# A change to a kernel

A Trainium2 kernel in raw Bass. Each change is traced through the code before it is run; then its result is given, and at the end why.

## The inputs

The reference program's inputs, by name, type and shape:

~~~text
L0_attn_x: float32 [8, 256, 128]
L0_attn_Wq: float32 [8, 128, 128]
L0_attn_bq: float32 [8, 128]
L0_attn_Wk: float32 [8, 128, 128]
L0_attn_bk: float32 [8, 128]
L0_attn_Wv: float32 [8, 128, 128]
L0_attn_bv: float32 [8, 128]
L0_attn_Wo: float32 [8, 128, 128]
L0_attn_bo: float32 [8, 128]
L0_attn_ln1_s: float32 [8, 128]
L0_attn_ln1_b: float32 [8, 128]
L0_attn_Wf1: float32 [8, 128, 512]
L0_attn_bf1: float32 [8, 512]
L0_attn_Wf2: float32 [8, 512, 128]
L0_attn_bf2: float32 [8, 128]
L0_attn_ln2_s: float32 [8, 128]
L0_attn_ln2_b: float32 [8, 128]
L0_ffn_router_w: float32 [128, 8]
L0_ffn_gate_w: float32 [8, 128, 128]
L0_ffn_up_w: float32 [8, 128, 128]
L0_ffn_down_w: float32 [8, 128, 128]
L0_ffn_shared_gate_w: float32 [128, 256]
L0_ffn_shared_up_w: float32 [128, 256]
L0_ffn_shared_down_w: float32 [256, 128]
L0_c: float32 [8, 128]
L0_wmod: float32 [128, 768]
~~~

## The kernel

This version passes the check below. Parts that the changes do not touch are left out, as marked.

~~~python
import math
from contextlib import ExitStack
import concourse.bass as bass
from concourse import mybir
ALU = mybir.AluOpType
ACT = mybir.ActivationFunctionType
F32 = mybir.dt.float32
F32R = mybir.dt.float32r
BF16 = mybir.dt.bfloat16
AX_X = mybir.AxisListType.X
P = 128
NB, L, D = 8, 256, 128
LAYERS, F = 8, 512
E = 8
G = 512
CH = NB * L // G
HB = G // L
T = G // P
FJ = F // P
NI = LAYERS * CH
SHARED = 2
U = SHARED + E
FIRST = 2
EPS_LN, EPS_Z, EPS_MOD = 1e-6, 1e-6, 1e-5
LN_SET = "natural_log_exp_and_others"
def adaln_block(nc, x, w_qkv, w_o, w_f1, w_f2, v_a, v_bo, v_ln1, v_bf1, v_bf2, v_ln2, c_t, w_mod,
                w_router, w_unit, ident_in, select_in, lower_in, out):
    with ExitStack() as ctx:
        def sb(name, shape, dt=F32):
            return ctx.enter_context(nc.sbuf_tensor(name, shape, dt))
        def sem(name):
            return ctx.enter_context(nc.semaphore(name))
        ident = sb("ident", [P, P])
        wqkv = sb("wqkv", [P, 3 * P])
        wo = sb("wo", [P, P])
        wf1 = sb("wf1", [P, F])
        wf2 = sb("wf2", [P, FJ, P])
        va = sb("va", [P, 3])
        vbo = sb("vbo", [P, 1])
# ... lines 40 to 42 left out
        vln2 = sb("vln2", [P, 2])
        x0 = sb("x0", [P, CH, T, D])
        xs = [sb(f"xs{c}", [P, G]) for c in range(CH)]
        x2 = [sb(f"x2_{c}", [P, G]) for c in range(CH)]
        vt = [sb(f"vt{c}", [P, G]) for c in range(CH)]
        ek, eq = sb("ek", [P, G]), sb("eq", [P, G])
        mk, mq = sb("mk", [P, G]), sb("mq", [P, G])
        kk, qk, kv_full = sb("kk", [P, G]), sb("qk", [P, G]), sb("kv_full", [P, G])
        lden, dd = sb("lden", [P, G]), sb("dd", [P, G])
        bk1, elu_q_sb, kpos = sb("bk1", [P, 1]), sb("elu_q_sb", [P, G]), sb("kpos", [P, HB])
        ksum, kvsum, rk = sb("ksum", [P, HB]), sb("kvsum", [P, HB]), sb("rk", [P, HB])
        nck = sb("nck", [P, HB])
        g1, y1, g2, y2 = sb("g1", [P, G]), sb("y1", [P, G]), sb("g2", [P, G]), sb("y2", [P, G])
# ... lines 56 to 63 left out
        c_eps, c_lneps, c_half = sb("c_eps", [P, 1]), sb("c_lneps", [P, 1]), sb("c_half", [P, T])
# ... lines 65 to 71 left out
        wr = sb("wr", [P, E])
        wu = sb("wu", [P, U, 3, P])
        wu_hi, wu_lo = sb("wu_hi", [P, U, 3, P], F32R), sb("wu_lo", [P, U, 3, P], F32R)
        h_hi = [sb(f"h_hi{i}", [P, G], F32R) for i in range(2)]
        h_lo = [sb(f"h_lo{i}", [P, G], F32R) for i in range(2)]
        sel32, sel = sb("sel32", [3 * E, E * P]), sb("sel", [P, E * P], F32R)
        lower = sb("lower", [P, E * E])
        zf = sb("zf", [P, G])
# ... lines 80 to 84 left out
        rank, comb, comb2 = sb("rank", [P, T, E]), sb("comb", [P, T, E]), sb("comb2", [P, T, E])
        cs = sb("cs", [P, T, 2, E])
        cst = [sb(f"cst{i}", [P, G], F32R) for i in range(2)]
        sg = [sb(f"sg{i}", [P, G]) for i in range(2)]
        su = [sb(f"su{i}", [P, G]) for i in range(2)]
        sc = [sb(f"sc{i}", [P, G]) for i in range(3)]
        sc_hi = [sb(f"sc_hi{i}", [P, G], F32R) for i in range(2)]
        sc_lo = [sb(f"sc_lo{i}", [P, G], F32R) for i in range(2)]
        yf = sb("yf", [P, G])
        ot = [sb(f"ot{i}", [P, T, D]) for i in range(2)]
        bank = [ctx.enter_context(nc.psum_tensor(f"bank{i}", [P, G], F32)) for i in range(8)]
        ps_k, ps_q, ps_v, ps_f0, ps_f1, ps_b, ps_d, ps_y = bank
        ps_ff = [ps_f0, ps_f1, ps_y, ps_k]
        gate_bank, up_bank = [ps_k, ps_f1], [ps_b, ps_f0]
        def gates(i):
            return gate_bank[i % 2] if i else ps_v
        ld = {k: sem(f"ld_{k}") for k in ("const", "mod", "moe", "wqkv", "va", "wo", "vbo", "vln1",
                                          "wf1", "vbf1", "wf2", "vbf2", "vln2")}
        ld["x0"] = [sem(f"ld_x0_{c}") for c in range(CH)]
        consts_set, padded = sem("consts_set"), sem("padded")
        silu_c, mod_mm, mod_copied, mod_done = sem("silu_c"), sem("mod_mm"), sem("mod_copied"), sem("mod_done")
        ga_parts = sem("ga_parts")
        k_mm, q_mm, v_mm = sem("k_mm"), sem("q_mm"), sem("v_mm")
        ek_ready, eq_ready = sem("ek_ready"), sem("eq_ready")
        bk1_ready, elu_q, kpos_ready = sem("bk1_ready"), sem("elu_q"), sem("kpos_ready")
        mk_ready, k_ready, mq_ready, q_ready = sem("mk_ready"), sem("k_ready"), sem("mq_ready"), sem("q_ready")
        rk_ready, kv_ready, nck_ready = sem("rk_ready"), sem("kv_ready"), sem("nck_ready")
        lden_ready, dd_ready, v_ready = sem("lden_ready"), sem("dd_ready"), sem("v_ready")
        wo_mm, g1_ready, y1_ready = sem("wo_mm"), sem("g1_ready"), sem("y1_ready")
        ff1_mm, h_ready, ff2_mm, g2_ready, y2_ready = (sem("ff1_mm"), sem("h_ready"), sem("ff2_mm"),
                                                       sem("g2_ready"), sem("y2_ready"))
        x2_ready, x_ready = sem("x2_ready"), sem("x_ready")
        to_tm = {k: sem(f"to_tm{k}") for k in "BDF"}
        bn_done = {k: sem(f"bn_done{k}") for k in "IBDF"}
        agg_done = {k: sem(f"agg_done{k}") for k in "IBDF"}
        var_ready = {k: sem(f"var_ready{k}") for k in "IBDF"}
# ... lines 121 to 136 left out
        out_rows = out.rearrange("(c h p j) d -> p c h j d", c=CH, h=HB, p=P)
        def buf(k, n):
            return f"F{n % 2}" if k == "F" else f"I{n}" if k == "I" else k
        def rows_of(k, n):
            return hf[n][:].rearrange("p (t d) -> p t d", t=T) if k == "I" else xh[k][:]
        def half(ap, h):
            return ap[:, h * L:(h + 1) * L]
        def has(n):
            return not isinstance(n, int) or 0 <= n < NI
        def wait(eng, s, value):
            if not isinstance(value, int) or value > 0:
                eng.wait_ge(s, value)
        def routed(i):
            return i // U * E + max(i % U - SHARED, 0)
        def run(extra, place):
            if extra and place in extra:
                extra[place]()
        def splits(i):
            return min(max(i - FIRST, 0), CH * U - FIRST - 2)
        def unit_done(eng, i):
            if i % U >= SHARED:
                eng.wait_ge(sc_ready, routed(i) + 1)
            else:
                eng.wait_ge(su_ready, i + 1)
        def slots(eng, one_slot, extra=None):
            one_slot(0, 0, 0, extra)
            for s in range(1, CH - 1):
                one_slot(s, s % CH, s // CH)
            with eng.Fori(0, LAYERS - 1) as i:
                for j in range(CH):
                    s = CH - 1 + j
                    one_slot(i * CH + s, s % CH, i + s // CH)
            one_slot(NI - 1, CH - 1, LAYERS - 1)
        block = ctx.enter_context(nc.Block())
        @block.sync
        def _(sp):
            for c in range(CH):
                x0_rows = x0[:, c, :, :].rearrange("p (h j) d -> p h j d", h=HB)
                sp.dma_start(x0_rows, x_rows[:, c]).then_inc(ld["x0"][c], 16)
                if c == 0:
                    sp.dma_start(ident[:], ident_in).then_inc(ld["const"], 16)
            def layer_loads(l, first):
                if not first:
                    sp.wait_ge(v_mm, CH * l)
                    sp.dma_start(wqkv[:], w_qkv[l]).then_inc(ld["wqkv"], 16)
                    sp.wait_ge(kv_ready, CH * l)
                    sp.wait_ge(elu_q, CH * l)
                    sp.wait_ge(bk1_ready, l)
                    sp.dma_start(va[:], v_a[l]).then_inc(ld["va"], 16)
                if not first:
                    sp.wait_ge(wo_mm, CH * l)
                sp.dma_start(wo[:], w_o[l]).then_inc(ld["wo"], 16)
                if not first:
                    sp.wait_ge(g1_ready, CH * l)
                sp.dma_start(vbo[:], v_bo[l]).then_inc(ld["vbo"], 16)
                if not first:
                    sp.wait_ge(x2_ready, HB * CH * l)
                sp.dma_start(vln1[:], v_ln1[l]).then_inc(ld["vln1"], 16)
                if not first:
                    sp.wait_ge(ff1_mm, FJ * CH * l)
                sp.dma_start(wf1[:], w_f1[l]).then_inc(ld["wf1"], 16)
                if not first:
                    sp.wait_ge(h_ready, FJ * CH * l)
                sp.dma_start(vbf1[:], v_bf1[l]).then_inc(ld["vbf1"], 16)
                if not first:
                    sp.wait_ge(ff2_mm, CH * l)
                sp.dma_start(wf2[:], w_f2[l]).then_inc(ld["wf2"], 16)
                if not first:
                    sp.wait_ge(g2_ready, CH * l)
                sp.dma_start(vbf2[:], v_bf2[l]).then_inc(ld["vbf2"], 16)
                if not first:
                    sp.wait_ge(x_ready, CH * l + CH)
                sp.dma_start(vln2[:], v_ln2[l]).then_inc(ld["vln2"], 16)
            layer_loads(0, True)
            sp.dma_start(wr[:], w_router).then_inc(ld["moe"], 16)
            sp.dma_start(sel32[:], select_in).then_inc(ld["moe"], 16)
            sp.dma_start(lower[:], lower_in).then_inc(ld["moe"], 16)
            for u in range(U):
                sp.dma_start(wu[:, u], w_unit[:, u]).then_inc(ld["moe"], 16)
            with sp.Fori(1, LAYERS) as l:
                layer_loads(l, False)
            for c in range(CH):
                sp.wait_ge(ot_ready, c + 1)
                ot_rows = ot[c % 2][:, :, :].rearrange("p (h j) d -> p h j d", h=HB)
                sp.dma_start(out_rows[:, c], ot_rows).then_inc(stored[c % 2], 16)
            for i in range(2):
                sp.wait_ge(stored[i], 16 * CH // 2)
        MOE_LOADS = 16 * (3 + U)
        ORDER = list(range(FIRST, U)) + list(range(FIRST))
        @block.tensor
        def _(pe):
            def transposes(out_bank, src, done):
                for j in range(T):
                    t = src[:, j, :] if len(src.shape) == 3 else src[:, j * P:(j + 1) * P]
                    mm = nc.tensor.transpose(out_bank[:, j * P:(j + 1) * P], t, ident[:])
                mm.then_inc(done, 1)
# ... lines 233 to 239 left out
            def keep_awake(n, out_bank):
                for _ in range(n):
                    nc.tensor.transpose(out_bank[:, 0:P], ident[:], ident[:])
            def first_to_fm(c):
                pe.wait_ge(normed["I"], c + 1)
                transposes([ps_f0, ps_f1, ps_b, ps_d][c], rows_of("I", c), to_fm["I"])
            def rest_to_fm():
                for c in range(1, CH):
                    first_to_fm(c)
            first_to_fm(0)
            def slot(s, c, l, extra=None):
                a, b, f, d = s, s - 1, s - 2, s - 3
                if has(a):
                    pe.wait_ge(x_ready, a + 1)
                    if c == 0:
                        pe.wait_ge(ld["wqkv"], 4 * a + 16)
                    if has(a - 3):
                        pe.wait_ge(h_ready, 4 * (a - 3) + 4)
                    elif has(a - 1):
                        pe.wait_ge(k_ready, a)
                    nc.tensor.matmul(ps_k[:], wqkv[:, 0:P], xs[c][:], start=True, stop=True).then_inc(k_mm, 1)
                    if has(a - 1):
                        pe.wait_ge(elu_q, a)
                    nc.tensor.matmul(ps_q[:], wqkv[:, P:2 * P], xs[c][:], start=True, stop=True).then_inc(q_mm, 1)
                    if has(a - 1):
                        pe.wait_ge(kv_ready, a)
                    nc.tensor.matmul(half(ps_v, 0), wqkv[:, 2 * P:3 * P], half(xs[c], 0), start=True, stop=True)
                if has(f):
                    pe.wait_ge(normed["B"], f + 1)
                    transposes(ps_b, xh["B"], to_fm["B"])
                if has(a):
                    nc.tensor.matmul(half(ps_v, 1), wqkv[:, 2 * P:3 * P], half(xs[c], 1),
                                     start=True, stop=True).then_inc(v_mm, 1)
                run(extra, "start")
                def last_norm_to_tm():
                    pe.wait_ge(y2_ready, d + 1)
                    pe.wait_ge(x_ready, d + CH)
                    transposes(ps_d, y2, to_tm["D"])
                if has(d) and has(b):
                    last_norm_to_tm()
                def ff1(j):
                    if j == 0:
                        wait(pe, g2_ready, f)
                        if isinstance(f, int) and f == 0:
                            pe.wait_ge(mod_copied, 1)
                        if (c - 2) % CH == 0:
                            pe.wait_ge(ld["wf1"], 4 * f + 16)
                    if j == 3:
                        pe.wait_ge(k_ready, a + 1 if has(a) else NI)
                        if not has(a):
                            pe.wait_ge(h_ready, 4 * f)
                    if j == 0:
                        for h in range(HB):
                            pe.wait_ge(x2_ready, HB * f + h + 1)
                            mm = nc.tensor.matmul(half(ps_ff[0], h), wf1[:, 0:P], half(x2[(c - 2) % CH], h),
                                                  start=True, stop=True)
                    else:
                        mm = nc.tensor.matmul(ps_ff[j][:], wf1[:, j * P:(j + 1) * P], x2[(c - 2) % CH][:],
                                              start=True, stop=True)
                    mm.then_inc(ff1_mm, 1)
                def ff2(j):
                    if j == 0 and (c - 2) % CH == 0:
                        pe.wait_ge(ld["wf2"], 4 * f + 16)
                    pe.wait_ge(h_ready, 4 * f + j + 1)
                    mm = nc.tensor.matmul(ps_f0[:], wf2[:, j, :], hid[:, j, :], start=(j == 0), stop=(j == FJ - 1))
                    if j == FJ - 1:
                        mm.then_inc(ff2_mm, 1)
                if has(f):
                    ff1(0)
                    ff1(1)
                    ff1(2)
                    if not has(a):
                        ff1(3)
                if has(b):
                    pe.wait_ge(v_ready, b + 1)
                    if (c - 1) % CH == 0:
                        pe.wait_ge(ld["wo"], 4 * b + 16)
                    wait(pe, x2_ready, HB * b)
                    if isinstance(b, int) and b == 0:
                        pe.wait_ge(x_ready, CH)
                    nc.tensor.matmul(ps_b[:], wo[:], vt[(c - 1) % CH][:], start=True, stop=True).then_inc(wo_mm, 1)
                if has(d) and not has(b):
                    last_norm_to_tm()
                run(extra, "before ff2")
                if has(f):
                    ff2(0)
                    if has(a):
                        ff1(3)
                run(extra, "middle")
                if has(f):
                    ff2(1)
                if has(b):
                    pe.wait_ge(y1_ready, b + 1)
                    transposes(ps_b, y1, to_tm["B"])
                if has(d):
                    pe.wait_ge(normed["D"], d + 1)
                    transposes(ps_d, xh["D"], to_fm["D"])
                if has(f):
                    ff2(2)
                    ff2(3)
            slots(pe, slot, {"middle": rest_to_fm})
            last = NI - 1
# ... lines 342 to 383 left out
            def last_to_fm():
                pe.wait_ge(normed["D"], NI)
                transposes(ps_v, xh["D"], to_fm["D"])
# ... lines 387 to 455 left out
            def scores_0():
                pe.wait_ge(ld["moe"], MOE_LOADS)
                scores(0)
            def unit_0():
                gate(0)
                up(0)
# ... lines 462 to 496 left out
        def _(act):
# ... lines 498 to 504 left out
            def first_norm(c):
                act.wait_ge(to_fm["I"], c + 1)
                for h in range(HB):
                    b = c * HB + h
                    ev = nc.scalar.activation(half(xs[c], h), half([ps_f0, ps_f1, ps_b, ps_d][c], h), ACT.Identity,
                                              bias=mod[:, 0, b:b + 1], scale=m1[:, 0, b:b + 1])
                ev.then_inc(x_ready, 1)
            def rest_of_first_norm():
                for c in range(1, CH):
                    first_norm(c)
            first_norm(0)
            act.wait_ge(consts_set, 4)
            def slot(s, c, l, extra=None):
                a, b, f, d = s, s - 1, s - 2, s - 3
                if has(d):
                    act.wait_ge(ff2_mm, d + 1)
                    if (c - 3) % CH == 0:
                        act.wait_ge(ld["vbf2"], 4 * d + 16)
                    nc.scalar.activation(g2[:], ps_f0[:], ACT.Gelu_apprx_tanh, bias=vbf2[:, 0:1]).then_inc(g2_ready, 1)
                run(extra, "start")
                if (has(a) or has(b)) and not (isinstance(s, int) and s == 1):
                    nc.scalar.preload_act_table_set(LN_SET)
                if has(b):
                    act.wait_ge(q_ready, b + 1)
                    nc.scalar.activation(lden[:], qk[:], ACT.Ln, bias=c_eps[:, 0:1]).then_inc(lden_ready, 1)
                    act.wait_ge(lden_ready, b + 1)
                    nc.scalar.activation(dd[:], lden[:], ACT.Exp, bias=c_lneps[:, 0:1], scale=-1.0).then_inc(dd_ready, 1)
                if has(a):
                    act.wait_ge(k_mm, a + 1)
                    if c == 0:
                        act.wait_ge(ld["va"], 4 * a + 16)
                    nc.scalar.activation(ek[:], ps_k[:], ACT.Exp, bias=va[:, 0:1]).then_inc(ek_ready, 1)
                    act.wait_ge(q_mm, a + 1)
                    nc.scalar.activation(eq[:], ps_q[:], ACT.Exp, bias=va[:, 1:2]).then_inc(eq_ready, 1)
                for j in range(FJ):
                    if has(f):
                        act.wait_ge(ff1_mm, 4 * f + j + 1)
                        if j == 0 and (c - 2) % CH == 0:
                            act.wait_ge(ld["vbf1"], 4 * f + 16)
                        nc.scalar.activation(hid[:, j, :], ps_ff[j][:], ACT.Gelu_apprx_tanh,
                                             bias=vbf1[:, j:j + 1]).then_inc(h_ready, 1)
                    if j == 0:
                        run(extra, "after the first gelu")
                    if j == 0 and has(b):
                        act.wait_ge(wo_mm, b + 1)
                        if (c - 1) % CH == 0:
                            act.wait_ge(ld["vbo"], 4 * b + 16)
                        nc.scalar.activation(g1[:], ps_b[:], ACT.Gelu_apprx_tanh, bias=vbo[:, 0:1]).then_inc(g1_ready, 1)
                    if j == 1:
                        run(extra, "middle")
                    if j == 3:
                        run(extra, "before the last norm")
                    if j == 3 and has(d):
                        act.wait_ge(to_fm["D"], d + 1)
                        if (c - 3) % CH == 0:
                            act.wait_ge(ld["vln2"], 4 * d + 16)
                        nc.scalar.activation(xs[(c - 3) % CH][:], ps_d[:], ACT.Identity,
                                             bias=vln2[:, 1:2], scale=vln2[:, 0:1]).then_inc(x_ready, 1)
                run(extra, "end")
            slots(act, slot, {"middle": rest_of_first_norm})
            act.wait_ge(ld["moe"], MOE_LOADS)
            def second_norm(c):
                act.wait_ge(to_fm["F"], c + 1)
                for h in range(HB):
                    b = c * HB + h
                    ev = nc.scalar.activation(half(hf[c], h), half(ps_v, h), ACT.Identity,
                                              bias=mod[:, 3, b:b + 1], scale=m1[:, 1, b:b + 1])
                ev.then_inc(hf_ready, 1)
# ... lines 573 to 647 left out
        def _(pool):
# ... lines 649 to 653 left out
            nc.gpsimd.memset(c_lneps[:], math.log(EPS_Z)).then_inc(consts_set, 1)
            nc.gpsimd.memset(c_tiny[:], 1e-30).then_inc(consts_set, 1)
            pool.wait_ge(consts_set, 4)
            def rstd(k, n):
                pool.wait_ge(var_ready[k], n + 1)
                nc.gpsimd.tensor_tensor(rs[buf(k, n)][:], ve[buf(k, n)][:], c_half[:], ALU.pow).then_inc(rstd_ready[k], 1)
            for c in range(CH):
                rstd("I", c)
            def slot(s, c, l, extra=None):
                a, b, d = s, s - 1, s - 3
                if has(d):
                    pool.wait_ge(g2_ready, d + 1)
                    nc.gpsimd.tensor_tensor(y2[:], g2[:], x2[(c - 3) % CH][:], ALU.add).then_inc(y2_ready, 1)
                    rstd("D", d)
                if has(b):
                    pool.wait_ge(g1_ready, b + 1)
                    nc.gpsimd.tensor_tensor(y1[:], g1[:], xs[(c - 1) % CH][:], ALU.add).then_inc(y1_ready, 1)
                if has(a):
                    pool.wait_ge(elu_q, a + 1)
                    pool.wait_ge(k_ready, a + 1)
                    nc.gpsimd.tensor_tensor(kpos[:], ksum[:], c_tiny[:], ALU.add).then_inc(kpos_ready, 1)
                    for h in range(HB):
                        qh = nc.gpsimd.tensor_scalar(half(qk, h), half(elu_q_sb, h), 1.0, ksum[:, h:h + 1],
                                                     ALU.add, ALU.mult)
                    qh.then_inc(q_ready, 1)
                run(extra, "end")
                if has(b):
                    rstd("B", b)
            def split_weights_lo(us):
                for u in us:
                    pool.wait_ge(wu_hi_ready, ORDER.index(u) + 1)
                    nc.gpsimd.tensor_tensor(wu_lo[:, u, :, :], wu[:, u, :, :], wu_hi[:, u, :, :].bitcast(F32),
                                            ALU.subtract).then_inc(wu_lo_ready, 1)
            slots(pool, slot)
            slot(NI, 0, LAYERS, {"end": lambda: rstd("F", 0)})
            split_weights_lo(ORDER[:2])
            slot(NI + 1, 1, LAYERS)
            split_weights_lo(ORDER[2:4])
            pool.wait_ge(g2_ready, NI)
            nc.gpsimd.tensor_tensor(y2[:], g2[:], x2[CH - 1][:], ALU.add).then_inc(y2_ready, 1)
            def split_h(c):
                if c >= 2:
# ... lines 696 to 701 left out
            for i in range(FIRST, CH * U - 2):
# ... lines 703 to 713 left out
                if k >= 2:
                    pool.wait_ge(down_mm, i - 1)
                nc.gpsimd.tensor_tensor(sc_lo[k % 2][:], sc[i % 3][:], sc_hi[k % 2][:].bitcast(F32),
                                        ALU.subtract).then_inc(sc_lo_ready, 1)
                if k + 6 < U:
                    split_weights_lo(ORDER[k + 6:k + 7])
        @block.vector
        def _(dve):
            def stats(k, n, src, eps):
                q = buf(k, n)
                for j in range(T):
                    bn = nc.vector.bn_stats(st[q][:, j, :], src[:, j, :])
                bn.then_inc(bn_done[k], 1)
                dve.wait_ge(bn_done[k], n + 1)
                s_even, s_odd = st[q][:, :, 1:3], st[q][:, :, 4:6]
                nc.vector.tensor_tensor(dif[q][:], s_even[:, :, 0], s_odd[:, :, 0], ALU.subtract)
                nc.vector.scalar_tensor_tensor(out=sq[q][:], in0=s_even[:, :, 1], scalar=D * eps, in1=s_odd[:, :, 1],
                                               op0=ALU.add, op1=ALU.add).then_inc(agg_done[k], 1)
                dve.wait_ge(agg_done[k], 3 * n + 1)
                nc.vector.scalar_tensor_tensor(out=dif2[q][:], in0=dif[q][:], scalar=0.25, in1=dif[q][:],
                                               op0=ALU.mult, op1=ALU.mult).then_inc(agg_done[k], 1)
                dve.wait_ge(agg_done[k], 3 * n + 2)
                nc.vector.scalar_tensor_tensor(out=ve[q][:], in0=sq[q][:], scalar=1.0 / D, in1=dif2[q][:],
                                               op0=ALU.mult, op1=ALU.add).then_inc(var_ready[k], 1)
                nc.vector.scalar_tensor_tensor(out=mean[q][:], in0=dif[q][:], scalar=-0.5, in1=s_even[:, :, 0],
                                               op0=ALU.mult, op1=ALU.add).then_inc(agg_done[k], 1)
            def normalize(k, n, src):
                q = buf(k, n)
                dve.wait_ge(agg_done[k], 3 * n + 3)
                dve.wait_ge(rstd_ready[k], n + 1)
                for j in range(T):
                    ap = nc.vector.tensor_scalar(rows_of(k, n)[:, j, :], src[:, j, :], mean[q][:, j:j + 1], rs[q][:, j:j + 1],
                                                 ALU.subtract, ALU.mult)
                ap.then_inc(normed[k], 1)
            def tiles(ps):
                return ps[:].rearrange("p (t d) -> p t d", t=T)
# ... lines 750 to 771 left out
            def slot(s, c, l, extra=None):
                a, b, f, d = s, s - 1, s - 2, s - 3
                if has(f):
# ... lines 775 to 777 left out
                    for h in range(HB):
                        nc.vector.tensor_scalar(half(x2[(c - 2) % CH], h), half(ps_b, h), vln1[:, 0:1], vln1[:, 1:2],
                                                ALU.mult, ALU.add).then_inc(x2_ready, 1)
                if has(b):
                    dve.wait_ge(nck_ready, b + 1)
                    dve.wait_ge(dd_ready, b + 1)
                    for h in range(HB):
                        vv = nc.vector.tensor_scalar(half(vt[(c - 1) % CH], h), half(dd, h), 1.0,
                                                     nck[:, h:h + 1], ALU.subtract, ALU.mult)
                    vv.then_inc(v_ready, 1)
                run(extra, "before the last norm")
                if has(d):
                    dve.wait_ge(to_tm["D"], d + 1)
                    stats("D", d, tiles(ps_d), EPS_LN)
                if has(a):
                    if c == 0:
                        dve.wait_ge(ld["va"], 16 * l + 16)
                        nc.vector.tensor_scalar(bk1[:], va[:, 0:1], 1.0, None, ALU.add).then_inc(bk1_ready, 1)
                    dve.wait_ge(ek_ready, a + 1)
                    nc.vector.tensor_scalar(mk[:], ek[:], 1.0, None, ALU.min).then_inc(mk_ready, 1)
                    if c == 0:
                        dve.wait_ge(bk1_ready, l + 1)
                    dve.wait_ge(eq_ready, a + 1)
                    nc.vector.tensor_scalar(mq[:], eq[:], 1.0, -1.0, ALU.min, ALU.add).then_inc(mq_ready, 1)
                    dve.wait_ge(mk_ready, a + 1)
                    for h in range(HB):
                        kh = nc.vector.scalar_tensor_tensor(out=half(kk, h), in0=half(ps_k, h), scalar=bk1[:, 0:1],
                                                            in1=half(mk, h), op0=ALU.add, op1=ALU.max,
                                                            accum_out=ksum[:, h:h + 1])
                    kh.then_inc(k_ready, 1)
                run(extra, "within the last norm")
                if has(d):
                    normalize("D", d, tiles(ps_d))
                run(extra, "after the last norm")
                if has(a):
                    dve.wait_ge(mq_ready, a + 1)
                    nc.vector.scalar_tensor_tensor(out=elu_q_sb[:], in0=ps_q[:], scalar=va[:, 1:2], in1=mq[:],
                                                   op0=ALU.add, op1=ALU.max).then_inc(elu_q, 1)
# ... lines 816 to 818 left out
                if has(a):
                    dve.wait_ge(k_ready, a + 1)
                    dve.wait_ge(v_mm, a + 1)
                    for h in range(HB):
                        kv = nc.vector.scalar_tensor_tensor(out=half(kv_full, h), in0=half(ps_v, h), scalar=va[:, 2:3],
                                                            in1=half(kk, h), op0=ALU.add, op1=ALU.mult,
                                                            accum_out=kvsum[:, h:h + 1])
                    kv.then_inc(kv_ready, 1)
                    dve.wait_ge(kpos_ready, a + 1)
                    nc.vector.reciprocal(rk[:], kpos[:]).then_inc(rk_ready, 1)
                run(extra, "within the first norm")
                if has(b):
                    normalize("B", b, tiles(ps_b))
                if has(a):
                    dve.wait_ge(kv_ready, a + 1)
                    dve.wait_ge(rk_ready, a + 1)
                    nc.vector.scalar_tensor_tensor(out=nck[:], in0=kvsum[:], scalar=-1.0, in1=rk[:],
                                                   op0=ALU.mult, op1=ALU.mult).then_inc(nck_ready, 1)
            slots(dve, slot)
            STEPS = 9
            def step(n, op):
                op.then_inc(rt, 1)
                dve.wait_ge(rt, n)
            def residual(c):
                dve.wait_ge(to_tm["F"], c + 1)
                nc.vector.tensor_tensor(x0[:, c], tiles(ps_q), x0[:, c], ALU.add).then_inc(x_new, 1)
            def residual_stats(c):
                dve.wait_ge(x_new, c + 1)
                stats("F", c, x0[:, c], EPS_MOD)
            def second_norm(c):
                if c:
                    dve.wait_ge(to_fm["F"], c)
                normalize("F", c, x0[:, c])
# ... lines 852 to 854 left out
            def v4(t):
                return t[:].rearrange("p t (a b) -> p t a b", a=E)
# ... lines 857 to 922 left out
                    stats("D", NI - 1, tiles(ps_v), EPS_LN)
                if i == U + 3:
                    normalize("D", NI - 1, tiles(ps_v))
# ... lines 926 to 943 left out
def kernel(**inputs):
# ... lines 945 to 947 left out
    def w(name):
        return np.asarray(inputs[name])
    def stack(*names):
        return np.ascontiguousarray(np.stack([w(n) for n in names], axis=-1))
# ... lines 952 to 955 left out
    sg = w("L0_ffn_shared_gate_w").reshape(D, 2, P)
    su = w("L0_ffn_shared_up_w").reshape(D, 2, P)
# ... lines 958 to 983 left out
    args = [nc.dram_tensor(k, a.shape, mybir.dt.from_np(a.dtype), kind="ExternalInput").ap() for k, a in arrays.items()]
    result = nc.dram_tensor("out_0", (NB * L, D), F32, kind="ExternalOutput").ap()
# ... lines 986 to 989 left out
~~~

## The check

Each version is built for the chip and then run in the instruction-level simulator with its race detector on. The run must end, and the outputs must be finite and agree with the reference within bounds. A version can fail by a data race, a semaphore race, a deadlock, NaN or inf, wrong values, a read of memory that it has not written, or a refusal by the build. The simulator fills memory that was never written with NaN and refuses most reads of bytes that still belong to an earlier tile. The race detector takes semaphore waits and drains, with what follows from them, as order. Queue order serves between TensorE's matmuls and transposes, except in the row-tile case below; on another engine it does not order a compute instruction's write after an earlier compute instruction's read, whatever the distance. It also counts as data races, when nothing orders them, two engines on one PSUM bank and 32-partition quadrant, reads included; two matmuls from different row tiles of one tiling mode into one bank and quadrant; and two Pool instructions in which different Q7 cores both read or both write the same 16 partitions, the cores being counted from each operand's start partition. A wait on an engine's compute instruction covers its earlier compute instructions. Most reads of SBUF or PSUM bytes last written under another tensor's name are refused, padding included.

## Change 1, to the kernel above

~~~diff
--- before.py
+++ after.py
@@ -32,6 +32,7 @@
             return ctx.enter_context(nc.semaphore(name))
         ident = sb("ident", [P, P])
         wqkv = sb("wqkv", [P, 3 * P])
+        wqkv_hi, wqkv_lo = sb("wqkv_hi", [P, 3 * P], F32R), sb("wqkv_lo", [P, 3 * P], F32R)
         wo = sb("wo", [P, P])
         wf1 = sb("wf1", [P, F])
         wf2 = sb("wf2", [P, FJ, P])
@@ -43,6 +44,8 @@
         vln2 = sb("vln2", [P, 2])
         x0 = sb("x0", [P, CH, T, D])
         xs = [sb(f"xs{c}", [P, G]) for c in range(CH)]
+        xs_hi = [sb(f"xs_hi{c}", [P, G], F32R) for c in range(CH)]
+        xs_lo = [sb(f"xs_lo{c}", [P, G], F32R) for c in range(CH)]
         x2 = [sb(f"x2_{c}", [P, G]) for c in range(CH)]
         vt = [sb(f"vt{c}", [P, G]) for c in range(CH)]
         ek, eq = sb("ek", [P, G]), sb("eq", [P, G])
@@ -72,8 +75,7 @@
         wr = sb("wr", [P, E])
         wu = sb("wu", [P, U, 3, P])
         wu_hi, wu_lo = sb("wu_hi", [P, U, 3, P], F32R), sb("wu_lo", [P, U, 3, P], F32R)
-        h_hi = [sb(f"h_hi{i}", [P, G], F32R) for i in range(2)]
-        h_lo = [sb(f"h_lo{i}", [P, G], F32R) for i in range(2)]
+        h_hi, h_lo = xs_hi[:2], xs_lo[:2]
         sel32, sel = sb("sel32", [3 * E, E * P]), sb("sel", [P, E * P], F32R)
         lower = sb("lower", [P, E * E])
         zf = sb("zf", [P, G])
@@ -85,11 +87,9 @@
         rank, comb, comb2 = sb("rank", [P, T, E]), sb("comb", [P, T, E]), sb("comb2", [P, T, E])
         cs = sb("cs", [P, T, 2, E])
         cst = [sb(f"cst{i}", [P, G], F32R) for i in range(2)]
-        sg = [sb(f"sg{i}", [P, G]) for i in range(2)]
-        su = [sb(f"su{i}", [P, G]) for i in range(2)]
+        sg, su = [ek, eq], [mk, mq]
         sc = [sb(f"sc{i}", [P, G]) for i in range(3)]
-        sc_hi = [sb(f"sc_hi{i}", [P, G], F32R) for i in range(2)]
-        sc_lo = [sb(f"sc_lo{i}", [P, G], F32R) for i in range(2)]
+        sc_hi, sc_lo = xs_hi[2:], xs_lo[2:]
         yf = sb("yf", [P, G])
         ot = [sb(f"ot{i}", [P, T, D]) for i in range(2)]
         bank = [ctx.enter_context(nc.psum_tensor(f"bank{i}", [P, G], F32)) for i in range(8)]
@@ -114,6 +114,8 @@
         ff1_mm, h_ready, ff2_mm, g2_ready, y2_ready = (sem("ff1_mm"), sem("h_ready"), sem("ff2_mm"),
                                                        sem("g2_ready"), sem("y2_ready"))
         x2_ready, x_ready = sem("x2_ready"), sem("x_ready")
+        x_hi_ready, x_lo_ready = sem("x_hi_ready"), sem("x_lo_ready")
+        wq_hi_ready, wq_lo_ready = sem("wq_hi_ready"), sem("wq_lo_ready")
         to_tm = {k: sem(f"to_tm{k}") for k in "BDF"}
         bn_done = {k: sem(f"bn_done{k}") for k in "IBDF"}
         agg_done = {k: sem(f"agg_done{k}") for k in "IBDF"}
@@ -141,6 +143,10 @@
             return hf[n][:].rearrange("p (t d) -> p t d", t=T) if k == "I" else xh[k][:]
         def half(ap, h):
             return ap[:, h * L:(h + 1) * L]
+        def plain(a):
+            return isinstance(a, int) and a < CH - 1
+        def splits_next(s, c):
+            return c == CH - 1 and not (isinstance(s, int) and s == NI - 1)
         def has(n):
             return not isinstance(n, int) or 0 <= n < NI
         def wait(eng, s, value):
@@ -158,10 +164,10 @@
                 eng.wait_ge(sc_ready, routed(i) + 1)
             else:
                 eng.wait_ge(su_ready, i + 1)
-        def slots(eng, one_slot, extra=None):
-            one_slot(0, 0, 0, extra)
-            for s in range(1, CH - 1):
-                one_slot(s, s % CH, s // CH)
+        def slots(eng, one_slot, *extras):
+            extras = extras + (None,) * (CH - 1 - len(extras))
+            for s in range(CH - 1):
+                one_slot(s, s % CH, s // CH, extras[s])
             with eng.Fori(0, LAYERS - 1) as i:
                 for j in range(CH):
                     s = CH - 1 + j
@@ -177,7 +183,8 @@
                     sp.dma_start(ident[:], ident_in).then_inc(ld["const"], 16)
             def layer_loads(l, first):
                 if not first:
-                    sp.wait_ge(v_mm, CH * l)
+                    sp.wait_ge(v_mm, CH * l - 1)
+                    sp.wait_ge(wq_lo_ready, l)
                     sp.dma_start(wqkv[:], w_qkv[l]).then_inc(ld["wqkv"], 16)
                     sp.wait_ge(kv_ready, CH * l)
                     sp.wait_ge(elu_q, CH * l)
@@ -249,49 +256,75 @@
             first_to_fm(0)
             def slot(s, c, l, extra=None):
                 a, b, f, d = s, s - 1, s - 2, s - 3
+                third = {"k": 0, "v": 2 * P, "q": P}
+                def qkv_high(key, bank):
+                    w = slice(third[key], third[key] + P)
+                    if plain(a):
+                        return nc.tensor.matmul(bank[:], wqkv[:, w], xs[c][:], start=True, stop=True)
+                    nc.tensor.matmul(bank[:], wqkv_hi[:, w], xs_hi[c][:], start=True, stop=False)
+                    return nc.tensor.matmul(bank[:], wqkv_lo[:, w], xs_hi[c][:], start=False, stop=False)
+                def qkv_low(key, bank):
+                    w = slice(third[key], third[key] + P)
+                    return nc.tensor.matmul(bank[:], wqkv_hi[:, w], xs_lo[c][:], start=False, stop=True)
                 if has(a):
                     pe.wait_ge(x_ready, a + 1)
-                    if c == 0:
-                        pe.wait_ge(ld["wqkv"], 4 * a + 16)
+                    if plain(a):
+                        pe.wait_ge(ld["wqkv"], 16)
+                    else:
+                        pe.wait_ge(x_hi_ready, a - CH + 2)
+                    if not plain(a) and (c == 0 or c == CH - 1):
+                        pe.wait_ge(wq_hi_ready, l + 1)
+                        pe.wait_ge(wq_lo_ready, l + 1)
                     if has(a - 3):
                         pe.wait_ge(h_ready, 4 * (a - 3) + 4)
                     elif has(a - 1):
                         pe.wait_ge(k_ready, a)
-                    nc.tensor.matmul(ps_k[:], wqkv[:, 0:P], xs[c][:], start=True, stop=True).then_inc(k_mm, 1)
+                    km = qkv_high("k", ps_k)
+                    if plain(a):
+                        km.then_inc(k_mm, 1)
+                    if has(a - 1):
+                        pe.wait_ge(kv_ready, a)
+                    vm = qkv_high("v", ps_v)
+                    if plain(a):
+                        vm.then_inc(v_mm, 1)
                     if has(a - 1):
                         pe.wait_ge(elu_q, a)
-                    nc.tensor.matmul(ps_q[:], wqkv[:, P:2 * P], xs[c][:], start=True, stop=True).then_inc(q_mm, 1)
-                    if has(a - 1):
-                        pe.wait_ge(kv_ready, a)
-                    nc.tensor.matmul(half(ps_v, 0), wqkv[:, 2 * P:3 * P], half(xs[c], 0), start=True, stop=True)
+                    qm = qkv_high("q", ps_q)
+                    if plain(a):
+                        qm.then_inc(q_mm, 1)
                 if has(f):
                     pe.wait_ge(normed["B"], f + 1)
                     transposes(ps_b, xh["B"], to_fm["B"])
-                if has(a):
-                    nc.tensor.matmul(half(ps_v, 1), wqkv[:, 2 * P:3 * P], half(xs[c], 1),
-                                     start=True, stop=True).then_inc(v_mm, 1)
+                if has(a) and not plain(a):
+                    pe.wait_ge(x_lo_ready, a - CH + 2)
+                    qkv_low("k", ps_k).then_inc(k_mm, 1)
+                    qkv_low("q", ps_q).then_inc(q_mm, 1)
                 run(extra, "start")
                 def last_norm_to_tm():
                     pe.wait_ge(y2_ready, d + 1)
                     pe.wait_ge(x_ready, d + CH)
+                    if has(d + CH - 1) and not (isinstance(d, int) and d == 0):
+                        pe.wait_ge(x_hi_ready, d + 1)
                     transposes(ps_d, y2, to_tm["D"])
                 if has(d) and has(b):
                     last_norm_to_tm()
+                if has(a) and not plain(a):
+                    qkv_low("v", ps_v).then_inc(v_mm, 1)
                 def ff1(j):
+                    if j == 2 and (c - 2) % CH == 0:
+                        pe.wait_ge(ld["wf1"], 4 * f + 16)
+                    if j == 2 and isinstance(f, int) and f == 0:
+                        pe.wait_ge(mod_copied, 1)
                     if j == 0:
                         wait(pe, g2_ready, f)
-                        if isinstance(f, int) and f == 0:
-                            pe.wait_ge(mod_copied, 1)
-                        if (c - 2) % CH == 0:
-                            pe.wait_ge(ld["wf1"], 4 * f + 16)
                     if j == 3:
                         pe.wait_ge(k_ready, a + 1 if has(a) else NI)
                         if not has(a):
                             pe.wait_ge(h_ready, 4 * f)
-                    if j == 0:
+                    if j == 2:
                         for h in range(HB):
                             pe.wait_ge(x2_ready, HB * f + h + 1)
-                            mm = nc.tensor.matmul(half(ps_ff[0], h), wf1[:, 0:P], half(x2[(c - 2) % CH], h),
+                            mm = nc.tensor.matmul(half(ps_ff[2], h), wf1[:, 2 * P:3 * P], half(x2[(c - 2) % CH], h),
                                                   start=True, stop=True)
                     else:
                         mm = nc.tensor.matmul(ps_ff[j][:], wf1[:, j * P:(j + 1) * P], x2[(c - 2) % CH][:],
@@ -305,11 +338,8 @@
                     if j == FJ - 1:
                         mm.then_inc(ff2_mm, 1)
                 if has(f):
+                    ff1(2)
                     ff1(0)
-                    ff1(1)
-                    ff1(2)
-                    if not has(a):
-                        ff1(3)
                 if has(b):
                     pe.wait_ge(v_ready, b + 1)
                     if (c - 1) % CH == 0:
@@ -320,14 +350,13 @@
                     nc.tensor.matmul(ps_b[:], wo[:], vt[(c - 1) % CH][:], start=True, stop=True).then_inc(wo_mm, 1)
                 if has(d) and not has(b):
                     last_norm_to_tm()
+                if has(f):
+                    ff1(1)
+                    ff1(3)
                 run(extra, "before ff2")
                 if has(f):
                     ff2(0)
-                    if has(a):
-                        ff1(3)
                 run(extra, "middle")
-                if has(f):
-                    ff2(1)
                 if has(b):
                     pe.wait_ge(y1_ready, b + 1)
                     transposes(ps_b, y1, to_tm["B"])
@@ -335,6 +364,7 @@
                     pe.wait_ge(normed["D"], d + 1)
                     transposes(ps_d, xh["D"], to_fm["D"])
                 if has(f):
+                    ff2(1)
                     ff2(2)
                     ff2(3)
             slots(pe, slot, {"middle": rest_to_fm})
@@ -512,6 +542,13 @@
             def rest_of_first_norm():
                 for c in range(1, CH):
                     first_norm(c)
+            def split_qkv_hi(l):
+                act.wait_ge(ld["wqkv"], 16 * l + 16)
+                wait(act, v_mm, CH * l)
+                nc.scalar.activation(wqkv_hi[:], wqkv[:], ACT.Copy).then_inc(wq_hi_ready, 1)
+            def first_high():
+                act.wait_ge(x_ready, CH)
+                nc.scalar.activation(xs_hi[CH - 1][:], xs[CH - 1][:], ACT.Copy).then_inc(x_hi_ready, 1)
             first_norm(0)
             act.wait_ge(consts_set, 4)
             def slot(s, c, l, extra=None):
@@ -527,41 +564,50 @@
                 if has(b):
                     act.wait_ge(q_ready, b + 1)
                     nc.scalar.activation(lden[:], qk[:], ACT.Ln, bias=c_eps[:, 0:1]).then_inc(lden_ready, 1)
-                    act.wait_ge(lden_ready, b + 1)
-                    nc.scalar.activation(dd[:], lden[:], ACT.Exp, bias=c_lneps[:, 0:1], scale=-1.0).then_inc(dd_ready, 1)
                 if has(a):
                     act.wait_ge(k_mm, a + 1)
                     if c == 0:
                         act.wait_ge(ld["va"], 4 * a + 16)
                     nc.scalar.activation(ek[:], ps_k[:], ACT.Exp, bias=va[:, 0:1]).then_inc(ek_ready, 1)
+                if has(b):
+                    act.wait_ge(lden_ready, b + 1)
+                    nc.scalar.activation(dd[:], lden[:], ACT.Exp, bias=c_lneps[:, 0:1], scale=-1.0).then_inc(dd_ready, 1)
+                if has(a):
                     act.wait_ge(q_mm, a + 1)
                     nc.scalar.activation(eq[:], ps_q[:], ACT.Exp, bias=va[:, 1:2]).then_inc(eq_ready, 1)
+                if has(b):
+                    act.wait_ge(wo_mm, b + 1)
+                    if (c - 1) % CH == 0:
+                        act.wait_ge(ld["vbo"], 4 * b + 16)
+                    nc.scalar.activation(g1[:], ps_b[:], ACT.Gelu_apprx_tanh, bias=vbo[:, 0:1]).then_inc(g1_ready, 1)
                 for j in range(FJ):
                     if has(f):
-                        act.wait_ge(ff1_mm, 4 * f + j + 1)
+                        act.wait_ge(ff1_mm, 4 * f + (2, 3, 1, 4)[j])
                         if j == 0 and (c - 2) % CH == 0:
                             act.wait_ge(ld["vbf1"], 4 * f + 16)
                         nc.scalar.activation(hid[:, j, :], ps_ff[j][:], ACT.Gelu_apprx_tanh,
                                              bias=vbf1[:, j:j + 1]).then_inc(h_ready, 1)
                     if j == 0:
                         run(extra, "after the first gelu")
-                    if j == 0 and has(b):
-                        act.wait_ge(wo_mm, b + 1)
-                        if (c - 1) % CH == 0:
-                            act.wait_ge(ld["vbo"], 4 * b + 16)
-                        nc.scalar.activation(g1[:], ps_b[:], ACT.Gelu_apprx_tanh, bias=vbo[:, 0:1]).then_inc(g1_ready, 1)
                     if j == 1:
                         run(extra, "middle")
                     if j == 3:
                         run(extra, "before the last norm")
+                    if j == 3 and has(a) and splits_next(s, c):
+                        split_qkv_hi(l + 1)
                     if j == 3 and has(d):
                         act.wait_ge(to_fm["D"], d + 1)
                         if (c - 3) % CH == 0:
                             act.wait_ge(ld["vln2"], 4 * d + 16)
                         nc.scalar.activation(xs[(c - 3) % CH][:], ps_d[:], ACT.Identity,
                                              bias=vln2[:, 1:2], scale=vln2[:, 0:1]).then_inc(x_ready, 1)
+                        if has(s + 1):
+                            act.wait_ge(v_mm, d + 1)
+                            nc.scalar.activation(xs_hi[(c - 3) % CH][:], ps_d[:], ACT.Identity,
+                                                 bias=vln2[:, 1:2], scale=vln2[:, 0:1]).then_inc(x_hi_ready, 1)
                 run(extra, "end")
-            slots(act, slot, {"middle": rest_of_first_norm})
+            slots(act, slot, {"middle": rest_of_first_norm}, None,
+                  {"before the last norm": lambda: (split_qkv_hi(0), first_high())})
             act.wait_ge(ld["moe"], MOE_LOADS)
             def second_norm(c):
                 act.wait_ge(to_fm["F"], c + 1)
@@ -659,6 +705,10 @@
                 nc.gpsimd.tensor_tensor(rs[buf(k, n)][:], ve[buf(k, n)][:], c_half[:], ALU.pow).then_inc(rstd_ready[k], 1)
             for c in range(CH):
                 rstd("I", c)
+            def split_x_lo(c, n):
+                pool.wait_ge(x_ready, n + CH)
+                pool.wait_ge(x_hi_ready, n + 1)
+                nc.gpsimd.tensor_tensor(xs_lo[c][:], xs[c][:], xs_hi[c][:].bitcast(F32), ALU.subtract).then_inc(x_lo_ready, 1)
             def slot(s, c, l, extra=None):
                 a, b, d = s, s - 1, s - 3
                 if has(d):
@@ -679,12 +729,16 @@
                 run(extra, "end")
                 if has(b):
                     rstd("B", b)
+                if has(d) and has(s + 1):
+                    pool.wait_ge(v_mm, d + 1)
+                    split_x_lo((c - 3) % CH, d + 1)
+                run(extra, "last")
             def split_weights_lo(us):
                 for u in us:
                     pool.wait_ge(wu_hi_ready, ORDER.index(u) + 1)
                     nc.gpsimd.tensor_tensor(wu_lo[:, u, :, :], wu[:, u, :, :], wu_hi[:, u, :, :].bitcast(F32),
                                             ALU.subtract).then_inc(wu_lo_ready, 1)
-            slots(pool, slot)
+            slots(pool, slot, None, None, {"last": lambda: split_x_lo(CH - 1, 0)})
             slot(NI, 0, LAYERS, {"end": lambda: rstd("F", 0)})
             split_weights_lo(ORDER[:2])
             slot(NI + 1, 1, LAYERS)
@@ -719,11 +773,13 @@
                     split_weights_lo(ORDER[k + 6:k + 7])
         @block.vector
         def _(dve):
-            def stats(k, n, src, eps):
+            def stats_of_rows(k, n, src):
                 q = buf(k, n)
                 for j in range(T):
                     bn = nc.vector.bn_stats(st[q][:, j, :], src[:, j, :])
                 bn.then_inc(bn_done[k], 1)
+            def variance(k, n, eps):
+                q = buf(k, n)
                 dve.wait_ge(bn_done[k], n + 1)
                 s_even, s_odd = st[q][:, :, 1:3], st[q][:, :, 4:6]
                 nc.vector.tensor_tensor(dif[q][:], s_even[:, :, 0], s_odd[:, :, 0], ALU.subtract)
@@ -737,6 +793,9 @@
                                                op0=ALU.mult, op1=ALU.add).then_inc(var_ready[k], 1)
                 nc.vector.scalar_tensor_tensor(out=mean[q][:], in0=dif[q][:], scalar=-0.5, in1=s_even[:, :, 0],
                                                op0=ALU.mult, op1=ALU.add).then_inc(agg_done[k], 1)
+            def stats(k, n, src, eps):
+                stats_of_rows(k, n, src)
+                variance(k, n, eps)
             def normalize(k, n, src):
                 q = buf(k, n)
                 dve.wait_ge(agg_done[k], 3 * n + 3)
@@ -779,32 +838,40 @@
                         nc.vector.tensor_scalar(half(x2[(c - 2) % CH], h), half(ps_b, h), vln1[:, 0:1], vln1[:, 1:2],
                                                 ALU.mult, ALU.add).then_inc(x2_ready, 1)
                 if has(b):
+                    dve.wait_ge(kv_ready, b + 1)
+                    dve.wait_ge(rk_ready, b + 1)
+                    nc.vector.scalar_tensor_tensor(out=nck[:], in0=kvsum[:], scalar=-1.0, in1=rk[:],
+                                                   op0=ALU.mult, op1=ALU.mult).then_inc(nck_ready, 1)
+                run(extra, "before the last norm")
+                if has(d):
+                    dve.wait_ge(to_tm["D"], d + 1)
+                    stats_of_rows("D", d, tiles(ps_d))
+                if has(b):
                     dve.wait_ge(nck_ready, b + 1)
                     dve.wait_ge(dd_ready, b + 1)
                     for h in range(HB):
                         vv = nc.vector.tensor_scalar(half(vt[(c - 1) % CH], h), half(dd, h), 1.0,
                                                      nck[:, h:h + 1], ALU.subtract, ALU.mult)
                     vv.then_inc(v_ready, 1)
-                run(extra, "before the last norm")
-                if has(d):
-                    dve.wait_ge(to_tm["D"], d + 1)
-                    stats("D", d, tiles(ps_d), EPS_LN)
                 if has(a):
                     if c == 0:
                         dve.wait_ge(ld["va"], 16 * l + 16)
                         nc.vector.tensor_scalar(bk1[:], va[:, 0:1], 1.0, None, ALU.add).then_inc(bk1_ready, 1)
                     dve.wait_ge(ek_ready, a + 1)
                     nc.vector.tensor_scalar(mk[:], ek[:], 1.0, None, ALU.min).then_inc(mk_ready, 1)
+                if has(d):
+                    variance("D", d, EPS_LN)
+                if has(a):
                     if c == 0:
                         dve.wait_ge(bk1_ready, l + 1)
-                    dve.wait_ge(eq_ready, a + 1)
-                    nc.vector.tensor_scalar(mq[:], eq[:], 1.0, -1.0, ALU.min, ALU.add).then_inc(mq_ready, 1)
                     dve.wait_ge(mk_ready, a + 1)
                     for h in range(HB):
                         kh = nc.vector.scalar_tensor_tensor(out=half(kk, h), in0=half(ps_k, h), scalar=bk1[:, 0:1],
                                                             in1=half(mk, h), op0=ALU.add, op1=ALU.max,
                                                             accum_out=ksum[:, h:h + 1])
                     kh.then_inc(k_ready, 1)
+                    dve.wait_ge(eq_ready, a + 1)
+                    nc.vector.tensor_scalar(mq[:], eq[:], 1.0, -1.0, ALU.min, ALU.add).then_inc(mq_ready, 1)
                 run(extra, "within the last norm")
                 if has(d):
                     normalize("D", d, tiles(ps_d))
@@ -824,17 +891,18 @@
                                                             in1=half(kk, h), op0=ALU.add, op1=ALU.mult,
                                                             accum_out=kvsum[:, h:h + 1])
                     kv.then_inc(kv_ready, 1)
-                    dve.wait_ge(kpos_ready, a + 1)
-                    nc.vector.reciprocal(rk[:], kpos[:]).then_inc(rk_ready, 1)
+                    if splits_next(s, c):
+                        split_qkv_lo(l + 1)
                 run(extra, "within the first norm")
                 if has(b):
                     normalize("B", b, tiles(ps_b))
                 if has(a):
-                    dve.wait_ge(kv_ready, a + 1)
-                    dve.wait_ge(rk_ready, a + 1)
-                    nc.vector.scalar_tensor_tensor(out=nck[:], in0=kvsum[:], scalar=-1.0, in1=rk[:],
-                                                   op0=ALU.mult, op1=ALU.mult).then_inc(nck_ready, 1)
-            slots(dve, slot)
+                    dve.wait_ge(kpos_ready, a + 1)
+                    nc.vector.reciprocal(rk[:], kpos[:]).then_inc(rk_ready, 1)
+            def split_qkv_lo(l):
+                dve.wait_ge(wq_hi_ready, l + 1)
+                nc.vector.tensor_tensor(wqkv_lo[:], wqkv[:], wqkv_hi[:].bitcast(F32), ALU.subtract).then_inc(wq_lo_ready, 1)
+            slots(dve, slot, None, None, {"within the first norm": lambda: split_qkv_lo(0)})
             STEPS = 9
             def step(n, op):
                 op.then_inc(rt, 1)
~~~

### Trace

1. The hunks in order, with CH = 4, NI = 32, HB = 2.
 - Buffers: adds `wqkv_hi`, `wqkv_lo`, four `xs_hi` and four `xs_lo`. `h_hi/h_lo` and `sc_hi/sc_lo` become aliases of the last two; `sg`, `su` alias `ek, eq` and `mk, mq`.
 - Semaphores: adds `x_hi_ready`, `x_lo_ready`, `wq_hi_ready`, `wq_lo_ready`.
 - `plain`, `splits_next`, and `slots` with extras per prologue slot.
 - SP: the `wqkv` reload waits `v_mm >= 4l-1` and `wq_lo_ready >= l`.
 - PE: q/k/v are three products each from a = 3 on; ff1 runs in the order 2, 0, 1, 3, and ff2(1) moves later.
 - ACT: `split_qkv_hi`, `first_high`, reordered `dd` and `g1`, new ff1 counts, a second activation into `xs_hi`.
 - Pool: `split_x_lo`. DVE: `stats` split in two, `nck` moved one slot later, `kh` before `mq`, `split_qkv_lo`.

2. Space: added are 2*1536 + 8*2048 = 19456 bytes per partition. Removed are h (8192), sc halves (8192), sg and su (8192), 24576 in all. The total shrinks by 5120 bytes, so space is no obstacle. The new operands are SBUF or PSUM on ACT, SBUF only on Pool, and `wqkv_lo` on DVE is SBUF only. No GpSimd access touches PSUM.

3. Does every high part exist before PE reads it? `first_high` in ACT slot 2 brings `x_hi_ready` to 1 and fills `xs_hi[3]`; PE at a = 3 waits for a-CH+2 = 1. ACT slot 3 has d = 0 and fills `xs_hi[0]`, count 2; a = 4 waits for 2. At a = 31 the wait is 29, made by slot 30 with d = 27. `x_lo_ready` has the same counts, from `split_x_lo(CH - 1, 0)` and then n = d+1. Slot 31 is excluded by `has(s + 1)`.

4. Are `xs_hi` and `xs_lo` overwritten too early? Both writers do `wait_ge(v_mm, d + 1)`, and PE places v low last, after k low and q low. That wait covers all reads of the chunk's old halves. `xs` itself, read by Pool, is next written four slots later, behind a `to_fm["D"]` that follows PE's `x_lo_ready` wait.

5. The weights. In plain slot 2 PE issues k, v, q, and SP waits only `v_mm >= 3`, which leaves the q product reading `wqkv`. The other wait, `wq_lo_ready >= 1`, comes from DVE slot 2, after DVE waited `eq_ready >= 3`, which ACT gives after `q_mm >= 3`. That closes it. For l = 2, PE reads only the split copies, and `wq_lo_ready >= 2` covers ACT's and DVE's reads. `split_qkv_hi(l+1)` waits `v_mm >= 4(l+1)`, so all uses of layer l's halves are over; the low split follows through `wq_hi_ready`.

6. Is there a cycle around the split? ACT slot 3 waits for `ld["wqkv"] >= 32`; SP needs only `v_mm >= 3` and `wq_lo_ready >= 1`. In slot 7 it needs 48; SP must first finish `layer_loads(1)`, whose last wait is `x_ready >= 8`, met in ACT slot 6. DVE's split waits for ACT's last gelu, hence ff1(3), hence `k_ready`, which DVE gives earlier in the slot. The new `vt` position needs `dd`, which sits behind `k_mm`, and PE reaches k low without needing this slot's `vt`. No cycle appears.

7. ff1 counts: issue order 2, 0, 1, 3 gives 4f+1 for j = 2, +2 for j = 0, +3 for j = 1, +4 for j = 3. The tuple `(2, 3, 1, 4)` indexed by j agrees. `ps_y` is free by the slot's `h_ready` wait, or by the preceding ff2(3) when a is absent. `ps_f0` waits `g2_ready`. `wf1` and `mod_copied` waits moved with the first product. The open q/k/v groups occupy separate banks from the transposes between them, so no start flag of another group clears their bits.

8. `nck` in the next slot: `kv_ready >= b+1` and `rk_ready >= b+1` cover its inputs and the older `vt` read. The next `kvsum` write comes after DVE's `nck_ready` wait. `ps_d` is now read twice by ACT; the added PE wait `x_hi_ready >= d+1` is exactly the previous slot's high read.

9. The high activation has other operands: `bias=vln2[:, 1:2], scale=vln2[:, 0:1]`. Who overwrites `vln2`? SP does, in `layer_loads(l)`, after `sp.wait_ge(x_ready, CH * l + CH)`; the diff leaves that line alone. At l = 1 the wait is for 8. `x_ready` starts at 4 from the first norms and d adds up to d+5, so 8 is met by d = 3 in slot 6. That increment is on the first activation only:
 `nc.scalar.activation(xs[(c - 3) % CH][:], ... ).then_inc(x_ready, 1)`
 The activation into `xs_hi[3]` follows it, since has(7) holds, and reads `vln2` of layer 0. The DMA of layer 1's `vln2` may start as soon as `x_ready` is 8.

10. Does another SP wait cover that read? Before it come `v_mm >= 3`, `wq_lo_ready >= 1`, `kv_ready`, `elu_q`, `wo_mm`, `g1_ready >= 4`, `x2_ready >= 8`, `ff1_mm >= 16`, `h_ready >= 16`, `ff2_mm >= 4` and `g2_ready >= 4`. All of these can be met without the d = 3 high activation: on ACT, g2 for d = 3 opens slot 6, and the h value belongs to slot 5. None waits `x_hi_ready >= 5`. Nor does the ACT instruction wait for the old load in a way that holds SP: its `ld["vln2"]` wait is at c-3 = 0 of each layer and concerns the load before. So nothing orders the read of `vln2` before the DMA write. A wait on the first activation covers earlier ACT work, not the later one. The same pair recurs at d = 7, 11 and so on to 27.

11. Remaining places: the late aliases (`sg` on `ek`, `h_hi` on `xs_hi`) have their writers in left-out or partly left-out lines, so nothing is claimed about them. Values are otherwise a high/low split of the same products, and no unwritten read appears in the printed lines.

12. Weighing: counts, banks and waits in steps 3 to 8 close, and no cycle appears. The `vln2` read by the second norm activation is left without any order against SP's reload, on every schedule, first at layer 1's load. Whether the numbers survive by timing does not matter to the race detector. The forecast is a data race in SBUF.

Verdict before the run: it fails with a data race (chance of passing: 4 in 100).

### Result

The version failed with a data race.

~~~text
RaceCondition: Single-core race (core 0)
WRITE(vln2) without proper synchronization with prior op READ(vln2) which is Activation instruction #80, but this WRITE is only synchronized with Activation instructions through #79. The current op is SDMA packets on HWDGE queue of SP (qSPDynamicHW) engines 0,1,2,3,4,5,6,7,8,9,10,11,12,13,14,15 (#35 on engine 0).
Prior Instruction I-1734 : ACT Activation wait:S[v_mm]>=R[Activation_tmp_1573] out=[dt.float32r@xs_hi3_set:[[512, 128], [1, 512]]] in=[dt.float32@bank6_set:[[512, 128], [1, 512]], dt.float32@vln2_set+1:[[2, 128], [1, 1]], dt.float32@vln2_set:[[2, 128], [1, 1]], 0] func=ActivationFunctionType.Identity  update:S[x_hi_ready]++1
Current Instruction I-143 :  SP DMACopy wait:S[x_ready]>=R[SP_tmp_140] out=[dt.float32@vln2_set:[[2, 128], [1, 2]], R64[SP_bcreg0_lo:SP_bcreg0_hi]] in=[dt.float32@in_v_ln2_set:R[SP_tmp_119][[2, 128], [1, 2]], R64[SP_bcreg0_lo:SP_bcreg0_hi]] queue=qSPDynamicHW mode=Copy oob_is_err=True cce_op=AluOpType.bypass single_packet=False ant_dge_precooked=True  update:S[ld_vln2]+=16
~~~

## Why change 1 failed

Another version passed the same check. Against the failing version:

~~~diff
--- before.py
+++ after.py
@@ -212,7 +212,7 @@
                     sp.wait_ge(g2_ready, CH * l)
                 sp.dma_start(vbf2[:], v_bf2[l]).then_inc(ld["vbf2"], 16)
                 if not first:
-                    sp.wait_ge(x_ready, CH * l + CH)
+                    sp.wait_ge(x_hi_ready, CH * l + 1)
                 sp.dma_start(vln2[:], v_ln2[l]).then_inc(ld["vln2"], 16)
             layer_loads(0, True)
             sp.dma_start(wr[:], w_router).then_inc(ld["moe"], 16)
~~~

The message names the pair. The prior read is the new ACT activation into `xs_hi[3]`, which takes `vln2[:, 1:2]` and `vln2[:, 0:1]` as bias and scale. The write is SP's reload, `sp.dma_start(vln2[:], v_ln2[l])`, behind `sp.wait_ge(x_ready, CH * l + CH)`.

Only the first norm activation, the one into `xs`, increments `x_ready`. Four first norms plus d = 0 to 3 bring it to 8, which meets the wait at l = 1. The activation into `xs_hi[3]` comes next on ACT and signals only `x_hi_ready`. The message puts the read at ACT #80 and the wait's cover at #79. The unchanged passing kernel had no second reader there, so its `x_ready` increment sat on the last use of `vln2`.

The repair waits `x_hi_ready >= CH * l + 1`. That semaphore is 1 after `first_high` and d+2 after slot d+3, so chunk d = 4l-1 gives exactly 4l+1. This orders both activations before the write, so it is a cure.

The deciding rule is in the check and the message: a wait on a compute instruction covers that one and its engine's earlier compute instructions, not the next. On a chip nothing orders the pair either. Whether a wrong scale or bias is read depends on timing: the Trainium skill's DMA page gives about 0.6 µs to the first byte. Not run on a chip.

The trace in hindsight. The forecast was right, by the real cause. Step 9 decided it by asking who overwrites `vln2` and placing the `x_ready` increment on the first activation only. Step 10 showed that no earlier SP wait reaches `x_hi_ready` 5; that list omits `bk1_ready >= 1`, which does not cover the read either.

Recounted: 19456 bytes added against 24576 removed, `x_ready` 8 at d = 3 in slot 6, waits 29 at a = 31, recurrence at d = 3, 7 and on to 27.

The pass of the repaired version settles, for this check, the doubts closed in steps 3 to 8, and also the late aliases that step 11 left open on omitted lines. No second fault was named.

To carry over. When a change adds a second reader of a reloaded buffer right after the instruction whose semaphore releases the reload, check that the loader's wait reaches the new last reader, with its count worked out for the last chunk of a layer.
